# A change to a kernel

A Trainium2 kernel in raw Bass. Each change is traced through the code before it is run; then its result is given, and at the end why.

## The inputs

From the reference program:

~~~python
kernel_name = 'mk_decoder_preln_d1_seqx_r2_3ebc81'
~~~

The reference program's inputs, by name, type and shape:

~~~text
x: float32 [4, 2048, 512]
ctx_1024: float32 [4, 77, 512]
L0_attn_log_dt: float32 [64]
L0_attn_log_Lambda_real: float32 [64]
L0_attn_Lambda_imag: float32 [64]
L0_attn_V: complex64 [64, 64]
L0_attn_Vinv: complex64 [64, 64]
L0_xattn_Wq: float32 [512, 512]
L0_xattn_Wk: float32 [512, 512]
L0_xattn_Wv: float32 [512, 512]
L0_xattn_Wo: float32 [512, 512]
L0_ffn_W_exp: float32 [512, 2048]
L0_ffn_b_exp: float32 [2048]
L0_ffn_up_weights: float32 [11, 1024, 2, 2]
L0_ffn_up_bias: float32 [2048]
L0_ffn_down_weights: float32 [11, 1024, 2, 2]
L0_ffn_W_con: float32 [2048, 512]
L0_ffn_b_con: float32 [512]
L0_ffn_down_bias: float32 [512]
~~~

## The kernel

This version passes the check below. Parts that the changes do not touch are left out, as marked.

~~~python
import concourse.bass as bass
from concourse import mybir
from contextlib import ExitStack
import math
def decoder_layer(nc, x, ctxT, log_dt, log_re, lam_im, vt, vinv, wqT, wkT, wvT, woT, wexpT, bexp, upbias,
                  lo_up, lo_dn, hi_up, hi_dn, wcon, bcon, dbias, ident_in, out):
    F32, F32R, I32 = mybir.dt.float32, mybir.dt.float32r, mybir.dt.int32
    ALU = mybir.AluOpType
    ACT = mybir.ActivationFunctionType
    AX = mybir.AxisListType
    P = 128
    NB, S, D = x.shape
    HS = vt.shape[0]
    L = ctxT.shape[2] // x.shape[0]
    HID = wexpT.shape[0]
    NH = 16
    HD = D // NH
    KC = D // P
    HPC = P // HD
    CK = HPC * L
    LP = L + L % 2
# ... lines 22 to 25 left out
    VW = [2 * HD, HPC * HD, HPC * HD]
    V_AT = [0, VW[0], VW[0] + VW[1], sum(VW)]
    assert 2 * L <= P + L and 2 * P < CK <= 2 * P + KB
    MC = HID // P
    LOS = 7
    HIS = 4
    LOW = lo_up.shape[1]
    GT = 512
    LG = P // MC
    XS = 5
    STAGES = 8
    T = GT // P
    NG = NB * S // GT
# ... lines 39 to 49 left out
    x1_d = nc.dram_tensor("x1_scratch", [NB * S, D], F32).ap()
    x2_d = nc.dram_tensor("x2_scratch", [NB * S, D], F32).ap()
    x1_st = x1_d.rearrange("(t g p) d -> g p t d", t=NB, p=P)
    x1_ld = x1_d.rearrange("(g t p) d -> g p t d", t=T, p=P)
# ... lines 54 to 63 stand in the diff
    WB, RING, GR = 2, 7, 4
    wup_d = nc.dram_tensor("wup_scratch", [P, UNITS, 2, HW], F32).ap()
    wdn_d = nc.dram_tensor("wdn_scratch", [P, UNITS, 2, HW], F32).ap()
    raw = lambda a: a.bitcast(F32)
    rows = lambda w: w.rearrange("(k p) n -> p k n", p=P)
    base = -(-nc.sbuf_base // 64) * 64
    class Region:
        def __init__(self, at):
            self.at = at
        def put(self, name, shape, dt):
            size = 4 * math.prod(shape[1:])
            t = nc.alloc_sbuf_tensor_at(name, shape, dt, offset=self.at)
            self.at += -(-size // 32) * 32
            return t
    keep = Region(base)
    ident = keep.put("ident", [P, P], F32)
    up_b = keep.put("up_b", [P, MC], F32)
# ... lines 81 to 93 left out
    after_keep = keep.at
    r1 = Region(after_keep)
    xa = r1.put("xa", [P, XS, T, D], F32)
# ... lines 97 to 103 stand in the diff
    xt1l = r1.put("xt1l", [P, 2, KC, GT], F32R)
    rh = r1.put("rh", [P, NB * HS], F32R)
    rl = r1.put("rl", [P, NB * HS], F32R)
    wb_at = r1.at
    xg = r1.put("xg", [P, MC, D], F32)
    yd = nc.alloc_sbuf_tensor_at("yd", [P, MC, D], F32, offset=wb_at)
    wgd_at = r1.at
    wgd = r1.put("wgd", [P, LOW], F32)
# ... lines 112 to 114 left out
    while len(stage_at) < STAGES:
        stage_at.append(r1.at)
        r1.at += 4 * D
# ... lines 118 to 129 stand in the diff
    ktl = rs.put("ktl", [P, KC, NB * L], F32R)
    assert rs.at <= after_keep + 4 * 3 * T * D
# ... lines 132 to 143 stand in the diff
    vi_s = rt.put("vi_s", [HS, HS, 2], F32)
    vr, vi, avr, avi, avn, t0, t1 = (rt.put(n, [HS, HS], F32) for n in ("vr", "vi", "avr", "avi", "avn", "t0", "t1"))
    ur2, ui2, un2 = (rt.put(n, [HS, 2, HS], F32) for n in ("ur2", "ui2", "un2"))
# ... lines 147 to 163 stand in the diff
    wqh = r2.put("wqh", [P, KC, D], F32R)
    wq_raw = nc.alloc_sbuf_tensor_at("wq_raw", [P, KC, D], F32, offset=r2.at)
# ... lines 166 to 199 left out
    X = r3.put("X", [P, 2 * T, D], F32)
    rawx = r3.put("rawx", [P, 4, 2, GT], F32)
    spots = []
    for at, end in ((after_keep, after_keep + 4 * T * D), (r3.at, es_end)):
# ... lines 204 to 212 left out
    U = nc.alloc_sbuf_tensor_at("U", [P, 4, GT], F32, offset=after_keep + 4 * T * D)
    before = spots[-1] + 8 * GT
# ... lines 215 to 221 left out
    for at, end in ((r3.at, nc.sbuf_usable_end), (before, ring_at), (after_keep + 8 * T * D, free_first)):
        at = -(-at // 32) * 32
# ... lines 224 to 227 left out
    for at in spots[2 * PROD:]:
        places += [at, at + 4 * GT]
    assert len(places) >= 4 * HC
    G = [[nc.alloc_sbuf_tensor_at(f"G{q}_{c}", [P, GT], F32, offset=places[4 * c + q]) for c in range(HC)] for q in range(4)]
    ob2 = nc.alloc_sbuf_tensor_at("ob2", [P, D], F32, offset=places[4 * HC - 1])
    lo_at = [MC * (2 ** (s + 1) - 2) for s in range(LOS + 1)]
    tup = wgu[:, lo_at[LOS - 1]:lo_at[LOS]]
    tdn = wgd[:, lo_at[LOS - 1]:lo_at[LOS]]
    with ExitStack() as ctx:
        def sem(name):
            return ctx.enter_context(nc.semaphore(name))
        ps = ctx.enter_context(nc.psum_tensor("ps", [P, 8, 512], F32))
        s5_loaded, ident_loaded, kctx_loaded, wv_loaded = (
            sem(n) for n in ("s5_loaded", "ident_loaded", "kctx_loaded", "wv_loaded"))
        lo_loaded = [sem("lo_up_loaded"), sem("lo_dn_loaded")]
# ... lines 243 to 249 stand in the diff
        kt_stored, v_stored = sem("kt_stored"), sem("v_stored")
        lo_step, tup_ready, tdn_ready = sem("lo_step"), sem("tup_ready"), sem("tdn_ready")
        bits_step, sel_step, path_ready, mq_ready = sem("bits_step"), sem("sel_step"), sem("path_ready"), sem("mq_ready")
        piece_pe, piece_act = sem("piece_pe"), sem("piece_act")
        stage_out = [sem(f"stage_out{i}") for i in range(STAGES)]
# ... lines 255 to 289 left out
        SLOTS, HI_SLOTS = 28, 24
# ... lines 291 to 297 left out
        UP_BANK = {A11: 0, S2: 1, S3: 2, A12: 0, S1: 3, A22: 2, S4: 3}
        DN_BANK = {A11: 0, S2: 2, S3: 4, A12: 0, S1: 2, A22: 4, S4: 2}
# ... lines 300 to 317 left out
        def after(eng, s, n):
            if not (isinstance(n, int) and n == 0):
                eng.wait_ge(s, n)
        class Link:
            def __init__(self, eng, s, n=0):
                self.eng, self.s, self.n = eng, s, n
            def __call__(self, ins, meanwhile=None):
                self.n = self.n + 1
                ins.then_inc(self.s, 1)
                if meanwhile:
                    meanwhile()
                self.eng.wait_ge(self.s, self.n)
        class Slots:
# ... lines 331 to 334 left out
            def done(self, ins, n):
                ins.then_inc(self.s, n - self.last)
# ... lines 337 to 349 left out
        assert [(h, c) for h, _, _, c, _ in pieces] == [(0, 0), (1, 0), (1, 1), (2, 1), (3, 1), (3, 2), (3, 2)]
        def split3(pe, bank, parts, first=True, last=True, go_on=False):
            n = 3 * len(parts)
            i = 0
            for ah, al, bh, bl in parts:
                for a, b in ((ah, bh), (ah, bl), (al, bh)):
# ... lines 356 to 367 stand in the diff
        def pieces_at(g, c):
            first, m = group_end(g) - PER_GROUP[g], PER_GROUP[g]
            return range(first + (m * c + 3) // KC, first + (m * c + m + 3) // KC)
# ... lines 371 to 374 left out
        def _(sp):
            for k, v in enumerate((log_dt, log_re, lam_im)):
                sp.dma_start(sm[:, k:k + 1], v).then_inc(s5_loaded, 16)
            sp.dma_start(vt_s[:, :, :], vt).then_inc(s5_loaded, 16)
            sp.dma_start(vi_s[:, :, :], vinv).then_inc(s5_loaded, 16)
# ... lines 380 to 389 stand in the diff
            load_x(0)
            wexp_v = wexpT.rearrange("(c p) n -> p c n", p=P)
            for q in range(4):
                sp.dma_start(xu[:, 4 * q:4 * q + 4, :], wexp_v[:, 4 * q:4 * q + 4, :]).then_inc(xu_loaded[q], 16)
                if q == 0:
                    load_x(1)
            sp.dma_start(be[:, :], bexp).then_inc(bias_loaded, 16)
            sp.dma_start(ubg[:, :], upbias.rearrange("(l j) c -> c l j", j=MC), allow_slow_non_contiguous=True).then_inc(bias_loaded, 16)
            sp.wait_ge(kv_lo, KC)
# ... lines 399 to 413 stand in the diff
            def load_v(b):
# ... lines 415 to 421 stand in the diff
                sp.wait_ge(x1_loaded, g * 16)
# ... lines 423 to 450 stand in the diff
                        if g and g + 4 < NG:
                            load_x(g + 4)
                        n = g - (NG - 3)
# ... lines 454 to 469 stand in the diff
            sp.wait_ge(v_zero, 1)
            load_v(0)
            sp.dma_start(wo_raw[:, :, :], rows(woT)).then_inc(wo_loaded, 16)
# ... lines 473 to 480 left out
            def turn(g):
                sp.wait_ge(x1_loaded, g * 16 + 32)
# ... lines 483 to 490 stand in the diff
                for to, m in ((first, c), (second, c + HC)):
                    sp.dma_start(to, d[m].rearrange("p (a n) -> p a n", a=2)).then_inc(wc_loaded, 16)
            def store_wc(n):
                sp.wait_ge(wc_lo, 2 * n + 2)
                if n < HC:
                    to = wup_d[:, PROD * n:PROD * (n + 1)]
                else:
                    to = wdn_d.rearrange("p (j k) h n -> p j k h n", k=HC)[:, :, n - HC]
                sp.dma_start(to[:, :, 0], raw(wc_h[:, :, :])).then_inc(wc_stored, 16)
                sp.dma_start(to[:, :, 1], wc_s[:, :, :]).then_inc(wc_stored, 16)
# ... lines 501 to 564 left out
        @block.gpsimd
        def _(pool):
# ... lines 567 to 575 stand in the diff
                        new = new.rearrange("p (c o l) -> p c o l", o=2, l=n)
                        old = old.rearrange("p (c l) -> p c l", l=n).unsqueeze(2).broadcast_to([P, MC, 2, n])
                    else:
                        new = new.rearrange("p (h o) -> p h o", o=2)
                        old = old.unsqueeze(2).broadcast_to([P, MC * n, 2])
                    ins = nc.gpsimd.tensor_tensor(new, new, old, ALU.mult)
                    if s < LOS - 1:
                        link(ins)
                    else:
                        ins.then_inc(ready, 1)
            low_paths(wgu, True, lo_loaded[0], tup_ready)
            nc.gpsimd.memset(mhalf[:, :], -0.5).then_inc(half_ready, 1)
            def rsqrt(n, read, count):
# ... lines 589 to 592 left out
                pool.wait_ge(ln_pow, n + 1)
                nc.gpsimd.tensor_tensor(nmr[:, :], nmean[:, :], rstd[:, :], ALU.mult).then_inc(ln_ready, 1)
# ... lines 595 to 615 stand in the diff
                        nc.gpsimd.memset(kh[:, b].bitcast(F32), 0.0)
                        nc.gpsimd.memset(kl[:, b].bitcast(F32), 0.0).then_inc(k_zero, 1)
            pool.wait_ge(s5_done, KC * NG)
            nc.gpsimd.memset(vh[:, :, :].bitcast(F32), 0.0)
            nc.gpsimd.memset(vl[:, :, :].bitcast(F32), 0.0)
            for e in es:
# ... lines 622 to 635 stand in the diff
                    e = es[t % 2][:, :, 0:CK].rearrange("p f (h k) -> p f h k", k=L)
                    r = rinv[:, t % 2, :].rearrange("p (f h) -> p f h", f=KC)
                    for f in range(KC):
                        mul = nc.gpsimd.tensor_tensor(e[:, f], e[:, f], r[:, f].unsqueeze(2).broadcast_to([P, HPC, L]), ALU.mult)
# ... lines 640 to 677 left out
        def _(act):
# ... lines 679 to 685 left out
            def apply(xs, xn, ready):
                for t in range(T):
                    ins = apply_tile(xs, xn, t)
                ins.then_inc(ready, 1)
# ... lines 690 to 696 left out
            def hi1_piece(g, c):
                act.wait_ge(t1_done, KC * g + c + 1)
                A(xt1h[:, g % 2, c, :], ps[:, c, :], ACT.Copy).then_inc(hi1_done, 1)
# ... lines 700 to 702 left out
            for f in range(KC):
                act.wait_ge(kv_pe, f + 1)
                A(kth[:, f, :], ps[:, 4 + f, 0:NB * L], ACT.Copy).then_inc(kv_hi, 1)
            act.wait_ge(r_zero, 1)
            for k in range(NB):
# ... lines 708 to 710 left out
                for h in range(min(2, NB - k)):
                    half = slice(h * HS, (h + 1) * HS)
                    hi = A(rh[half, (k + h) * HS:(k + h + 1) * HS], ps[half, k, 0:HS], ACT.Copy, scale=2.0)
# ... lines 714 to 732 stand in the diff
                apply(x1[:, g % 4], xn2, xn2_ready)
            def hi_pre(out, n):
# ... lines 735 to 741 stand in the diff
                        if g + 1 < NG:
# ... lines 743 to 745 left out
                    if g == NG - 2 and c == 1:
                        act.wait_ge(wq_loaded, 16)
                        act.wait_ge(x1_stored, 16 * (NG - 4))
                        A(wqh[:, :, :], wq_raw[:, :, :], ACT.Copy, scale=SCALE).then_inc(wq_hi, 1)
# ... lines 750 to 781 left out
            def attn_act(g, has):
# ... lines 783 to 833 left out
                if g == NG:
# ... lines 835 to 837 left out
                    act.wait_ge(wc_stored, 32 * NG)
# ... lines 839 to 846 stand in the diff
                exp(2)
# ... lines 848 to 852 left out
                if isinstance(g, int) and g == 0:
                    act.wait_ge(wo_loaded, 16)
                    A(woh[:, :, :], wo_raw[:, :, :], ACT.Copy).then_inc(wo_hi, 1)
            attn_loop(act, attn_act)
            def gelu(p, c, q, i, chunk, src=None):
# ... lines 858 to 860 left out
                A(dst, dst if src is None else src, ACT.Gelu, bias=up_b[:, chunk:chunk + 1]).then_inc(gelu_done, 1)
# ... lines 862 to 915 left out
        def _(dve):
# ... lines 917 to 964 left out
            def moments(n, others=(None,) * 4):
# ... lines 966 to 976 left out
                V.tensor_scalar(var_e[:, :], sq[:, :], 1.0 / D, EPS, ALU.mult, ALU.add).then_inc(ln_var, 1)
# ... lines 978 to 983 left out
            picks = Link(dve, sel_step)
            def bit_masks():
                dve.wait_ge(ident_loaded, 16)
                V.tensor_reduce(same[:, :], ident[:, :].rearrange("p (c l) -> p l c", l=LG), AX.X, ALU.add)
                for b in range(HIS):
                    cols = ident[:, :].rearrange("p (a v r) -> p v a r", v=2, r=LG << b)
                    for v in range(2):
                        ins = V.tensor_reduce(bits[:, b, v:v + 1], cols[:, v], AX.XY, ALU.add)
                ins.then_inc(bits_step, 1)
# ... lines 993 to 1046 stand in the diff
                dve.wait_ge(s5_pe, k + 1)
# ... lines 1048 to 1063 stand in the diff
                    half = slice(h * HS, (h + 1) * HS)
                    cols = slice((k + h) * HS, (k + h + 1) * HS)
                    lo = V.scalar_tensor_tensor(rl[half, cols], ps[half, k, 0:HS], 2.0,
                                                rh[half, cols].bitcast(F32), ALU.mult, ALU.subtract)
                lo.then_inc(r_lo, 1)
            def lo1_piece(g, c):
                dve.wait_ge(hi1_done, KC * g + c + 1)
                sub(xt1l[:, g % 2, c, :], ps[:, c, :], xt1h[:, g % 2, c, :]).then_inc(lo1_done, 1)
# ... lines 1072 to 1076 left out
            def spread2(g, tiles):
# ... lines 1078 to 1080 left out
                if tiles[-1] == T - 1:
                    ins.then_inc(ln_step, 1)
            def moments2(g):
                moments(NG + g)
            def lo_pre(out, hi, n):
                dve.wait_ge(pre_hi, n + 1)
                sub(out, ps[:, n % KC, :], hi).then_inc(pre_lo, 1)
# ... lines 1088 to 1155 left out
            def attn_dve(g, has):
# ... lines 1157 to 1228 left out
                lo_v(3)
                if g == NG:
# ... lines 1231 to 1238 stand in the diff
                lo_x(2)
                residual(0, -1)
# ... lines 1241 to 1266 left out
            add = lambda o, a, b: V.tensor_tensor(o, a, b, ALU.add)
# ... lines 1268 to 1381 left out
        def _(pe):
# ... lines 1383 to 1386 left out
            for f in range(KC):
                for k in range(KC):
                    mm = pe.matmul(ps[:, 4 + f, 0:NB * L], wk[:, k, f * P:(f + 1) * P], cT[:, k, :], start=(k == 0), stop=(k == KC - 1))
                mm.then_inc(kv_pe, 1)
            flat = lambda w: w[:, :, :].rearrange("q a p -> q (a p)")
            pe.wait_ge(s5_dve, 2)
            U = (flat(ur2), flat(ui2), flat(un2))
            pe.wait_ge(wv_loaded, 16)
            for k in range(NB):
                if k == 0:
                    two(ps[:, 0, 0:HS], U[0], vr[:, :], U[2], vi[:, :])
                    two(ps[0:HS, 0, 128:256], vr[:, :], U[0], vi[:, :], U[2])
                    mm = two(ps[0:HS, 0, 256:384], vr[:, :], U[1], vi[:, :], U[0])
                else:
                    pe.wait_ge(s5_dve, 3 + k)
                    wr, wi = wr2[k - 1][:, :], wi2[k - 1][:, :]
                    mm = two(ps[:, k, 0:HS], wr, avr[:, :], wi, avn[:, :])
                    if k < NB - 1:
# ... lines 1405 to 1413 stand in the diff
                    pe.wait_ge(xn1_ready, T * g + 2 * h + 2)
                    for b in range(2 * KC):
# ... lines 1416 to 1418 left out
                        mm = pe.transpose(ps[:, c, at:at + P], xn1[:, (h * 2 * KC + b) * P:(h * 2 * KC + b + 1) * P], ident[:, :])
                        if h == 1 and b % 2 == 1:
                            mm.then_inc(t1_done, 1)
            def out1(g, c):
# ... lines 1423 to 1425 left out
                for b in range(2):
                    for h in range(2):
# ... lines 1428 to 1430 left out
                        mm = split3(pe, ps[:, 4 + n % 2, out_at - w:out_at],
                                    [(xt1h[:, g % 2, c, sl], xt1l[:, g % 2, c, sl], rh[:, 0:w], rl[:, 0:w])],
                                    first=(h == 0), last=(h == 1))
                mm.then_inc(s5_done, 1)
            def piece(n):
                after(pe, piece_act, max(n - 1, 0))
                bank = ps[:, 6 + n % 2, :]
                if n < BL:
                    c = n - LU
                    if c == 0:
                        pe.wait_ge(tup_ready, 1)
# ... lines 1442 to 1477 stand in the diff
                for t in range(T):
                    mm = pe.transpose(bank[:, t * P:(t + 1) * P], xn2[:, t, c * P:(c + 1) * P], ident[:, :])
                return mm
            def query(bank, o):
                cols = slice(o * P, (o + 1) * P)
                return split3(pe, bank, [(wqh[:, k, cols], wql[:, k, cols], xt2h[:, k, :], xt2l[:, k, :]) for k in range(KC)])
# ... lines 1484 to 1490 stand in the diff
                else:
                    pe.wait_ge(xn2_ready, 1)
# ... lines 1493 to 1506 left out
            pe.wait_ge(piece_act, PIECES)
            def turn3(p, i, bank):
# ... lines 1509 to 1512 left out
                mm.then_inc(x3_pe, 1)
# ... lines 1514 to 1722 left out
    by_chunk = lambda v: f(v.reshape(hid // 128, 128).T)
# ... lines 1724 to 1757 left out
~~~

## The check

Each version is built for the chip and then run in the instruction-level simulator with its race detector on. The run must end, and the outputs must be finite and agree with the reference within bounds. A version can fail by a data race, a semaphore race, a deadlock, NaN or inf, wrong values, a read of memory that it has not written, or a refusal by the build. The simulator fills memory that was never written with NaN and refuses most reads of bytes that still belong to an earlier tile.

## Change 1, to the kernel above

~~~diff
--- before.py
+++ after.py
@@ -54,10 +54,14 @@
     x2_g = x2_d.rearrange("(g t p) d -> g p t d", t=T, p=P)
     out_g = out.rearrange("b s d -> (b s) d").rearrange("(g t p) d -> g p t d", t=T, p=P)
     kt_d = nc.dram_tensor("kt_scratch", [2, P, KC, NB * L], F32).ap()
-    v_d = nc.dram_tensor("v_scratch", [2, L, NB, D], F32).ap()
+    VT = -(-NB * L // P)
+    v_rows = [min(P, NB * L - P * i) for i in range(VT)]
+    v_d = nc.dram_tensor("v_scratch", [2, NB * L, D], F32).ap()
+    wl_d = nc.dram_tensor("wlow_scratch", [HID, D], F32).ap()
+    wh_d = nc.dram_tensor("whigh_scratch", [HID, D], F32).ap()
     wu_d = nc.dram_tensor("wu_scratch", [MC, P, D], F32).ap()
     wd_d = nc.dram_tensor("wd_scratch", [MC, P, D], F32).ap()
-    b_d = nc.dram_tensor("b_scratch", [P, MC], F32).ap()
+    b_d = [nc.dram_tensor(n, [4, D], F32).ap() for n in ("blow_scratch", "bhigh_scratch")]
     PROD, HC, HW = 7, MC // 2, D // 2
     UNITS = HC * PROD
     NP = NG // 2
@@ -97,7 +101,9 @@
     wa_at = r1.at
     xu = r1.put("xu", [P, MC, D], F32)
     yg = nc.alloc_sbuf_tensor_at("yg", [P, MC, D], F32, offset=wa_at)
-    mq = [r1.put(n, [P, MC, P], F32) for n in ("mq_up", "mq_dn")]
+    mq = [r1.put("mq_up", [P, MC, P], F32)]
+    mq_dn_at = r1.at
+    mq.append(r1.put("mq_dn", [P, MC, P], F32))
     xn1 = r1.put("xn1", [P, T * D], F32)
     xt1_at = r1.at
     xt1h = r1.put("xt1h", [P, 2, KC, GT], F32R)
@@ -118,12 +124,17 @@
     stage = [nc.alloc_sbuf_tensor_at(f"stage{i}", [P, D], F32, offset=at) for i, at in enumerate(stage_at)]
     paths = [r1.put(n, [P, MC, MC], F32) for n in ("path_up", "path_dn")]
     be = r1.put("be", [P, MC], F32)
-    blo = r1.put("blo", [P, MC], F32)
+    ubs = r1.put("ubs", [P, MC], F32)
     bg = r1.put("bg", [P, MC], F32)
     ubg = r1.put("ubg", [P, MC], F32)
     bits = r1.put("bits", [P, HIS, 2], F32)
     same = r1.put("same", [P, LG], F32)
-    assert r1.at <= nc.sbuf_usable_end
+    sel, tree = [], []
+    for m, n in enumerate(("up", "dn")):
+        sel.append([r1.put(f"sel_{n}{b}", [P, MC, 1 << (b if m == 0 else HIS - 1 - b), 2], F32) for b in range(HIS)])
+        tree.append([r1.put(f"tree_{n}{i}", [P, MC, 4 << i], F32) for i in range(2)])
+    print(r1.at, nc.sbuf_usable_end, base)
+    assert r1.at <= nc.sbuf_usable_end, (r1.at, nc.sbuf_usable_end)
     rs = Region(after_keep + 4 * T * D)
     cT = rs.put("cT", [P, KC, NB * L], F32)
     kth = rs.put("kth", [P, KC, NB * L], F32R)
@@ -132,12 +143,14 @@
     rs = Region(wb_at)
     wk = rs.put("wk", [P, KC, D], F32)
     wv = rs.put("wv", [P, KC, D], F32)
-    vsh = rs.put("vsh", [L, NB, D], F32R)
-    vsl = rs.put("vsl", [L, NB, D], F32R)
+    vsh = rs.put("vsh", [P, VT, D], F32R)
+    vsl = rs.put("vsl", [P, VT, D], F32R)
     assert rs.at <= wgd_at
     half_at = lambda t, i: xt1_at + 4 * KC * GT * (2 * t + i)
-    hw_at = [half_at(0, 1), after_keep]
-    hw = [nc.alloc_sbuf_tensor_at(n, [P, MC, HIS, MC // 2, 2, 2], F32, offset=at) for n, at in zip(("hw_up", "hw_dn"), hw_at)]
+    hw_up = nc.alloc_sbuf_tensor_at("hw_up", [P, MC, HIS, MC // 2, 2, 2], F32, offset=half_at(0, 1))
+    hw_dn = nc.alloc_sbuf_tensor_at("hw_dn", [P, MC, HIS, MC // 2, 2, 2], F32, offset=mq_dn_at)
+    rest = [hw_up] + [nc.alloc_sbuf_tensor_at(f"rest{i}", [P, MC, HIS, MC // 4 >> i, 2, 2], F32, offset=half_at(i % 2, 0))
+                      for i in range(HIS - 1)]
     rt = Region(half_at(1, 1))
     sm = rt.put("sm", [HS, 32], F32)
     vt_s = rt.put("vt_s", [HS, HS, 2], F32)
@@ -147,17 +160,6 @@
     wr2 = [rt.put(f"wr2_{k}", [HS, 2 * HS], F32) for k in range(NB - 1)]
     wi2 = [rt.put(f"wi2_{k}", [HS, 2 * HS], F32) for k in range(NB - 1)]
     assert rt.at <= half_at(1, 1) + 4 * KC * GT
-    sel, rest, tree = [], [], []
-    for m, n in enumerate(("up", "dn")):
-        rt = Region(half_at(m, 0))
-        other = rt.at
-        rt.at += 4 * MC * HIS * MC
-        sel.append([rt.put(f"sel_{n}{b}", [P, MC, 1 << (b if m == 0 else HIS - 1 - b), 2], F32) for b in range(HIS)])
-        rest.append([hw[m]] + [nc.alloc_sbuf_tensor_at(f"rest_{n}{i}", [P, MC, HIS, MC // 4 >> i, 2, 2], F32,
-                                                       offset=hw_at[m] if i % 2 else other)
-                               for i in range(HIS - 1)])
-        tree.append([rt.put(f"tree_{n}{i}", [P, MC, 4 << i], F32) for i in range(2)])
-        assert rt.at <= half_at(m, 0) + 4 * KC * GT
     r2 = Region(after_keep)
     x1 = r2.put("x1", [P, 4, T, D], F32)
     free_first = r2.at
@@ -243,7 +245,9 @@
         xu_loaded = [sem(f"xu_loaded{q}") for q in range(4)]
         bias_loaded, yg_loaded = sem("bias_loaded"), sem("yg_loaded")
         hw_loaded = [sem("hw_up_loaded"), sem("hw_dn_loaded")]
-        blo_stored, bg_loaded = sem("blo_stored"), sem("bg_loaded")
+        bg_loaded, ubs_loaded, upb_ready, pool_sel = sem("bg_loaded"), sem("ubs_loaded"), sem("upb_ready"), sem("pool_sel")
+        xg_loaded = [sem(f"xg_loaded{q}") for q in range(4)]
+        yd_loaded = [sem(f"yd_loaded{q}") for q in range(4)]
         s5_act, s5_dve, s5_pe = sem("s5_act"), sem("s5_dve"), sem("s5_pe")
         r_zero, r_hi, r_lo = sem("r_zero"), sem("r_hi"), sem("r_lo")
         kv_pe, kv_hi, kv_lo = sem("kv_pe"), sem("kv_hi"), sem("kv_lo")
@@ -356,12 +360,11 @@
                     mm = pe.matmul(bank, a, b, start=first and i == 0, stop=last and i == n - 1, skip_group_check=go_on)
                     i += 1
             return mm
-        LU, BL, UH, BH, DH, DL = 0, MC, MC + 1, 2 * MC + 1, 2 * MC + 2, 3 * MC + 2
-        PIECES = 4 * MC + 2
-        PER_GROUP = [6, 6, 5, 0, 4, 4, 4, 5, 4, 4, 4, 4, 0, 5, 5, 6]
+        LU, BL, UH, DH, BH, DL = 0, MC, MC + 4, 2 * MC + 4, 3 * MC + 4, 3 * MC + 8
+        PIECES = 4 * MC + 8
+        PER_GROUP = [6, 6, 4, 4, 4, 4, 4, 4, 4, 4, 4, 4, 4, 5, 5, 6]
         assert sum(PER_GROUP) == PIECES and len(PER_GROUP) == NG
-        staged = lambda n: n - (n > BL) - (n > BH)
-        stage_turns = lambda n: 16 * (staged(n) // STAGES)
+        stage_turns = lambda n, i: 16 * ((n - i + STAGES - 1) // STAGES)
         xslot = lambda g: (g + 3) % XS
         x_turns = lambda g: 16 * (g // XS + 1)
         group_end = lambda g: sum(PER_GROUP[:g + 1])
@@ -380,10 +383,9 @@
             sp.dma_start(ident[:, :], ident_in).then_inc(ident_loaded, 16)
             sp.dma_start(cT[:, :, :], ctxT).then_inc(kctx_loaded, 16)
             sp.dma_start(wk[:, :, :], rows(wkT)).then_inc(kctx_loaded, 16)
+            sp.dma_start(wv[:, :, :], rows(wvT)).then_inc(wv_loaded, 16)
             by_row = lambda w: w.rearrange("q s k e -> q (s k e)").unsqueeze(0).broadcast_to([MC, P, HIS * (MC // 2) * 4])
-            sp.dma_start(hw[0][:, :, :, :, :, :], by_row(hi_up)).then_inc(hw_loaded[0], 16)
-            sp.dma_start(hw[1][:, :, :, :, :, :], by_row(hi_dn)).then_inc(hw_loaded[1], 16)
-            sp.dma_start(wv[:, :, :], rows(wvT)).then_inc(wv_loaded, 16)
+            sp.dma_start(hw_up[:, :, :, :, :, :], by_row(hi_up)).then_inc(hw_loaded[0], 16)
             sp.dma_start(wgu[:, :], lo_up).then_inc(lo_loaded[0], 16)
             def load_x(g):
                 sp.dma_start(xa[:, xslot(g), :, :], x_g[g]).then_inc(x_loaded[xslot(g)], 16)
@@ -399,15 +401,17 @@
             sp.dma_start(kt_d[0], raw(kth[:, :, :])).then_inc(kt_stored, 16)
             sp.dma_start(kt_d[1], raw(ktl[:, :, :])).then_inc(kt_stored, 16)
             sp.dma_start(wgd[:, :], lo_dn).then_inc(lo_loaded[1], 16)
-            sp.wait_ge(path_ready, 2)
             load_x(2)
-            sp.wait_ge(kv_lo, KC + NB)
-            sp.dma_start(v_d[0], raw(vsh[:, :, :])).then_inc(v_stored, 16)
-            sp.dma_start(v_d[1], raw(vsl[:, :, :])).then_inc(v_stored, 16)
+            sp.wait_ge(kv_lo, KC + VT)
+            for hl, t in ((0, vsh), (1, vsl)):
+                full = NB * L // P
+                sp.dma_start(v_d[hl, 0:full * P].rearrange("(i p) n -> p i n", p=P), raw(t[:, 0:full, :])).then_inc(v_stored, 16)
+                sp.dma_start(v_d[hl, full * P:], raw(t[0:v_rows[full], full, :])).then_inc(v_stored, 16)
             sp.wait_ge(kt_stored, 32)
             load_x(3)
             load_x(4)
-            sp.wait_ge(v_stored, 32)
+            sp.dma_start(hw_dn[:, :, :, :, :, :], by_row(hi_dn)).then_inc(hw_loaded[1], 16)
+            sp.wait_ge(v_stored, 64)
             def load_k(b):
                 for hl, t in ((0, kh), (1, kl)):
                     sp.dma_start(raw(t[:, b % 2, :, 0:L]), kt_d[hl, :, :, b * L:(b + 1) * L]).then_inc(k_loaded, 16)
@@ -415,7 +419,7 @@
                 for hl, t in ((0, vh), (1, vl)):
                     for h, r, n, c, at in pieces:
                         to = V_AT[c] + h * HD
-                        src = v_d[hl, r:r + n, b, :].rearrange("k (f n) -> k f n", f=KC)
+                        src = v_d[hl, b * L + r:b * L + r + n, :].rearrange("k (f n) -> k f n", f=KC)
                         sp.dma_start(raw(t[at:at + n, :, to:to + HD]),
                                      src[:, :, h * HD:(h + 1) * HD]).then_inc(v_loaded, 16)
             def load_x1(g):
@@ -423,28 +427,45 @@
                 sp.dma_start(x1[:, g % 4, :, :], x1_ld[g]).then_inc(x1_loaded, 16)
             def piece_out(n):
                 sp.wait_ge(piece_act, n + 1)
-                if n == BL:
-                    sp.dma_start(b_d, blo[:, :]).then_inc(blo_stored, 16)
-                    sp.wait_ge(blo_stored, 16)
-                    sp.dma_start(bg[:, :], b_d.rearrange("(l j) c -> c l j", j=MC), allow_slow_non_contiguous=True).then_inc(bg_loaded, 16)
-                    return
-                if n == BH:
-                    return
-                src, out = stage[staged(n) % STAGES][:, :], stage_out[staged(n) % STAGES]
+                src, out = stage[n % STAGES], stage_out[n % STAGES]
                 if n < BL:
-                    c = n - LU
-                    sp.dma_start(xg[c * LG:(c + 1) * LG, :, :], src).then_inc(out, 16)
+                    sp.dma_start(wl_d[P * (n - LU):P * (n - LU + 1)], src[:, :]).then_inc(out, 16)
+                elif n < UH:
+                    sp.dma_start(b_d[0][n - BL:n - BL + 1], src[0:1, :]).then_inc(out, 16)
+                elif n < DH:
+                    sp.dma_start(wu_d[n - UH], src[:, :]).then_inc(out, 16)
                 elif n < BH:
-                    sp.dma_start(wu_d[n - UH], src).then_inc(out, 16)
+                    sp.dma_start(wh_d.rearrange("(p j) n -> j p n", j=MC)[n - DH], src[:, :]).then_inc(out, 16)
                 elif n < DL:
-                    sp.dma_start(yd[n - DH:P:MC, :, :], src).then_inc(out, 16)
+                    sp.dma_start(b_d[1][n - BH:n - BH + 1], src[0:1, :]).then_inc(out, 16)
                 else:
-                    to = wd_d.rearrange("j (c l) n -> c l j n", c=MC)
-                    sp.dma_start(to[n - DL], src).then_inc(out, 16)
+                    sp.dma_start(wd_d.rearrange("j (c l) n -> c l j n", c=MC)[n - DL], src[:, :]).then_inc(out, 16)
+            def staged(n):
+                for i, out in enumerate(stage_out):
+                    sp.wait_ge(out, stage_turns(n, i))
+            def regrouped(n):
+                if n == BL - 1:
+                    staged(BL)
+                    by_group = wl_d.rearrange("(p j) n -> p j n", j=MC)
+                    for q in range(4):
+                        sp.dma_start(xg[:, 4 * q:4 * q + 4, :], by_group[:, 4 * q:4 * q + 4, :]).then_inc(xg_loaded[q], 16)
+                    sp.dma_start(yg[:, :, :], wcon.rearrange("(p j) n -> p j n", j=MC)).then_inc(yg_loaded, 16)
+                elif n == UH + 3:
+                    staged(UH)
+                    sp.dma_start(bg[:, :], b_d[0].rearrange("a (q j) -> (a q) j", j=MC)).then_inc(bg_loaded, 16)
+                elif n == BH - 1:
+                    staged(BH)
+                    by_chunk = wh_d.rearrange("(c p) n -> p c n", p=P)
+                    for q in range(4):
+                        sp.dma_start(yd[:, 4 * q:4 * q + 4, :], by_chunk[:, 4 * q:4 * q + 4, :]).then_inc(yd_loaded[q], 16)
+                elif n == DL + 3:
+                    staged(DL)
+                    sp.dma_start(ubs[:, :], b_d[1].rearrange("a (q p) -> p (a q)", p=P), allow_slow_non_contiguous=True).then_inc(ubs_loaded, 16)
             for g in range(NG):
                 for c in range(KC):
                     for n in pieces_at(g, c):
                         piece_out(n)
+                        regrouped(n)
                     if c == 1:
                         if g:
                             stored(sp, x1_stored, g - 1)
@@ -454,16 +475,13 @@
                         if n in (0, 1):
                             after(sp, x1_loaded, n * 16)
                             sp.dma_start(x1[:, n, :, :], x1_ld[n]).then_inc(x1_loaded, 16)
-                    if (g, c) == (3, 0):
-                        sp.wait_ge(piece_pe, BL)
-                        sp.dma_start(yg[:, :, :], wcon.rearrange("(p j) n -> p j n", j=MC)).then_inc(yg_loaded, 16)
                 sp.wait_ge(x1_ready, KC * g + KC)
                 sp.dma_start(x1_st[g], xa[:, xslot(g), :, :]).then_inc(x1_stored, 16)
                 if g == 8:
                     sp.wait_ge(k_zero, 1)
                     load_k(0)
                 if g == 11:
-                    sp.wait_ge(piece_pe, DL)
+                    sp.wait_ge(piece_pe, BH)
                     sp.dma_start(wq_raw[:, :, :], rows(wqT)).then_inc(wq_loaded, 16)
             stored(sp, x1_stored, NG - 1)
             load_x1(2)
@@ -483,8 +501,8 @@
                 store_x2(g)
                 sp.dma_start(x1[:, (g + 2) % 4, :, :], x1_ld[g + 2]).then_inc(x1_loaded, 16)
             def load_wc(n):
-                for out in stage_out:
-                    sp.wait_ge(out, stage_turns(PIECES))
+                for i, out in enumerate(stage_out):
+                    sp.wait_ge(out, stage_turns(PIECES, i))
                 after(sp, wc_stored, 32 * n)
                 d, c = (wu_d, n) if n < HC else (wd_d, n - HC)
                 first, second = (wc_s[:, 0:3:2], wc_s[:, 3:6:2]) if n < HC else (wc_s[:, 0:4:3], wc_s[:, 2:6:3])
@@ -567,9 +585,9 @@
             nc.gpsimd.memset(rh[:, :].bitcast(F32), 0.0)
             nc.gpsimd.memset(rl[:, :].bitcast(F32), 0.0).then_inc(r_zero, 1)
             link = Link(pool, lo_step)
-            def low_paths(w, up, loaded, ready):
+            def low_paths(w, up, loaded, ready, stages=range(1, LOS)):
                 pool.wait_ge(loaded, 16)
-                for s in range(1, LOS):
+                for s in stages:
                     n = 2 ** s
                     old, new = w[:, lo_at[s - 1]:lo_at[s]], w[:, lo_at[s]:lo_at[s + 1]]
                     if up:
@@ -595,21 +613,56 @@
             rsqrt(0, xn1_ready, 0)
             def high_matrix(m):
                 pool.wait_ge(path_ready, m + 1)
-                if m == 0:
-                    out = mq[0][:, :, :].rearrange("p j (c l) -> p (j c) l", l=LG)
-                    path = paths[0][:, :, :].rearrange("p j c -> p (j c)").unsqueeze(2).broadcast_to([P, MC * MC, LG])
-                    eye = same[:, :].unsqueeze(1).broadcast_to([P, MC * MC, LG])
-                else:
-                    out = mq[1][:, :, :].rearrange("p j (l c) -> p j l c", l=LG)
-                    path = paths[1][:, :, :].unsqueeze(2).broadcast_to([P, MC, LG, MC])
-                    eye = same[:, :].unsqueeze(1).unsqueeze(3).broadcast_to([P, MC, LG, MC])
+                out = mq[m][:, :, :].rearrange("p j (c l) -> p (j c) l", l=LG)
+                path = paths[m][:, :, :].rearrange("p j c -> p (j c)").unsqueeze(2).broadcast_to([P, MC * MC, LG])
+                eye = same[:, :].unsqueeze(1).broadcast_to([P, MC * MC, LG])
                 nc.gpsimd.tensor_tensor(out, path, eye, ALU.mult).then_inc(mq_ready, 1)
-            low_paths(wgd, False, lo_loaded[1], tdn_ready)
+            picks = Link(pool, pool_sel)
+            def pick(out, first, second, b, shape):
+                mask = [bits[:, b, v:v + 1].unsqueeze(2) for v in range(2)]
+                if len(shape) == 4:
+                    mask = [m.unsqueeze(3) for m in mask]
+                nc.gpsimd.tensor_tensor(out, first, mask[0].broadcast_to(shape), ALU.mult)
+                picks(nc.gpsimd.tensor_tensor(second, second, mask[1].broadcast_to(shape), ALU.mult))
+                picks(nc.gpsimd.tensor_tensor(out, out, second, ALU.add))
+            def pick_down(b):
+                pool.wait_ge(bits_step, 1)
+                pool.wait_ge(hw_loaded[1], 16)
+                step, q = 1 << b, MC // 2 >> b
+                ends = [hw_dn[:, :, b, 0:MC // 2:step, v, :] for v in range(2)]
+                pick(sel[1][b][:, :, :, :], ends[0], ends[1], b, [P, MC, q, 2])
+                for s in range(b + 1, HIS):
+                    w = hw_dn[:, :, s].rearrange("p j q o i -> p j q (o i)")
+                    pick(w[:, :, 0:MC // 2:2 * step, :], w[:, :, 0:MC // 2:2 * step, :], w[:, :, step:MC // 2:2 * step, :], b, [P, MC, q // 2, 4])
+            def join_down():
+                n, first = 2, sel[1][HIS - 1][:, :, 0, :]
+                for s, out in zip(range(HIS - 2, -1, -1), (tree[1][0][:, :, :], tree[1][1][:, :, :], paths[1][:, :, :])):
+                    new = out.rearrange("p j (h i) -> p j h i", i=2)
+                    old = first.unsqueeze(3).broadcast_to([P, MC, n, 2])
+                    ins = nc.gpsimd.tensor_tensor(new, old, sel[1][s][:, :, :, :], ALU.mult)
+                    if s:
+                        picks(ins)
+                    first, n = out, 2 * n
+                pool.wait_ge(path_ready, 1)
+                ins.then_inc(path_ready, 1)
             rsqrt(1, xn1_ready, T)
             for g in range(NG - 1):
                 rsqrt(g + 2, xn1_ready, T * (g + 2))
-                if g < 2:
-                    high_matrix(g)
+                if g == 0:
+                    high_matrix(0)
+                if g == 1:
+                    low_paths(wgd, False, lo_loaded[1], tdn_ready, range(1, LOS - 1))
+                if g == 2:
+                    low_paths(wgd, False, lo_loaded[1], tdn_ready, range(LOS - 1, LOS))
+                if g == 3:
+                    pick_down(0)
+                if g == 4:
+                    pick_down(1)
+                    pick_down(2)
+                if g == 5:
+                    pick_down(3)
+                    join_down()
+                    high_matrix(1)
                 if g == 8:
                     pool.wait_ge(piece_pe, DH)
                     for b in range(2):
@@ -622,14 +675,17 @@
                 z = nc.gpsimd.memset(e[:, :, CK:CKP], 0.0)
             z.then_inc(v_zero, 1)
             pool.wait_ge(v_zero, 1)
+            pool.wait_ge(ubs_loaded, 16)
+            pool.wait_ge(bias_loaded, 32)
+            nc.gpsimd.tensor_tensor(up_b[:, :], ubs[:, :], ubg[:, :], ALU.add).then_inc(upb_ready, 1)
             def norm(g, has):
                 if not has(0):
                     return
                 if has(1):
                     rsqrt(NG + 1 + g, xn2_ready, g + 1)
                 if g == 0:
-                    for out in stage_out:
-                        pool.wait_ge(out, stage_turns(PIECES))
+                    for i, out in enumerate(stage_out):
+                        pool.wait_ge(out, stage_turns(PIECES, i))
                     nc.gpsimd.memset(pt2[:, :, :].bitcast(F32), 0.0).then_inc(p_zero, 1)
                 for t in range(T):
                     pool.wait_ge(rinv_ready, T * g + t + 1)
@@ -714,19 +770,18 @@
                 hi.then_inc(r_hi, 1)
                 if k == NB - 1:
                     apply1(0)
-                act.wait_ge(kv_pe, KC + k + 1)
-                A(vsh[:, k, :], ps[0:L, 4 + k, :], ACT.Copy).then_inc(kv_hi, 1)
+                if k < VT:
+                    act.wait_ge(kv_pe, KC + k + 1)
+                    A(vsh[0:v_rows[k], k, :], ps[0:v_rows[k], 4 + k, :], ACT.Copy).then_inc(kv_hi, 1)
             for c in range(KC):
                 hi1_piece(0, c)
             apply1(1)
             def piece_back(n):
                 act.wait_ge(piece_pe, n + 1)
                 bank = ps[:, 6 + n % 2, :]
-                if n in (BL, BH):
-                    ins = A(blo[:, :] if n == BL else up_b[:, :], bank[:, 0:MC], ACT.Copy)
-                else:
-                    after(act, stage_out[staged(n) % STAGES], stage_turns(n))
-                    ins = A(stage[staged(n) % STAGES][:, :], bank, ACT.Copy)
+                after(act, stage_out[n % STAGES], 16 * (n // STAGES))
+                rows = 1 if BL <= n < UH or BH <= n < DL else P
+                ins = A(stage[n % STAGES][0:rows, :], bank[0:rows], ACT.Copy)
                 ins.then_inc(piece_act, 1)
             def apply2(g):
                 act.wait_ge(ln_ready, NG + g + 1)
@@ -735,7 +790,6 @@
                 act.wait_ge(pre_pe, n + 1)
                 A(out, ps[:, n % KC, :], ACT.Copy).then_inc(pre_hi, 1)
             act.wait_ge(tup_ready, 1)
-            act.wait_ge(tdn_ready, 1)
             for g in range(NG):
                 for c in range(KC):
                     for d in {0: (0, 1), 1: (2, 3)}.get(c, ()):
@@ -839,8 +893,9 @@
                     for o in SPLIT_ORDER:
                         hi_x3(0, o)
                 if isinstance(g, int) and g == 0:
-                    for out in stage_out:
-                        act.wait_ge(out, stage_turns(PIECES))
+                    act.wait_ge(upb_ready, 1)
+                    for i, out in enumerate(stage_out):
+                        act.wait_ge(out, stage_turns(PIECES, i))
                     act.wait_ge(p_zero, 1)
                 hi_p(0, 0)
                 hi_x(2)
@@ -993,54 +1048,33 @@
             def pick(out, first, second, b):
                 picks(V.tensor_scalar(out, first, bits[:, b, 0:1], None, ALU.mult))
                 return V.scalar_tensor_tensor(out, second, bits[:, b, 1:2], out, ALU.mult, ALU.add)
-            def pick_bit(m, i):
-                b = HIS - 1 - i if m == 0 else i
-                cur, left = rest[m][i], HIS - i
+            def pick_up(i):
+                b = HIS - 1 - i
+                cur = rest[i]
                 if i == 0:
                     dve.wait_ge(bits_step, 1)
-                    dve.wait_ge(hw_loaded[m], 16)
-                if m == 0:
-                    ends = cur[:, :, b].rearrange("p j q o i -> p j (q o) i")
-                    last = pick(sel[m][b][:, :, :, :].rearrange("p j q o -> p j (q o)"), ends[:, :, :, 0], ends[:, :, :, 1], b)
-                else:
-                    for o in range(2):
-                        last = pick(sel[m][b][:, :, :, o], cur[:, :, b, :, 0, o], cur[:, :, b, :, 1, o], b)
-                if left > 1:
-                    to = rest[m][i + 1][:, :, :, :, :, :]
-                    if m == 0:
-                        part = cur[:, :, :, :, :, :].rearrange("p j s (h q) o i -> p (j s) h (q o i)", h=2)
-                        to = to.rearrange("p j s q o i -> p (j s) (q o i)")
-                    else:
-                        part = cur[:, :, :, :, :, :].rearrange("p j s (q h) o i -> p (j s q) h (o i)", h=2)
-                        to = to.rearrange("p j s q o i -> p (j s q) (o i)")
+                    dve.wait_ge(hw_loaded[0], 16)
+                ends = cur[:, :, b].rearrange("p j q o i -> p j (q o) i")
+                last = pick(sel[0][b][:, :, :, :].rearrange("p j q o -> p j (q o)"), ends[:, :, :, 0], ends[:, :, :, 1], b)
+                if b:
+                    part = cur[:, :, :, :, :, :].rearrange("p j s (h q) o i -> p (j s) h (q o i)", h=2)
+                    to = rest[i + 1][:, :, :, :, :, :].rearrange("p j s q o i -> p (j s) (q o i)")
                     last = pick(to, part[:, :, 0], part[:, :, 1], b)
                 picks(last)
-            def join(m):
-                n = 2
-                at = range(HIS) if m == 0 else range(HIS - 1, -1, -1)
-                first = sel[m][at[0]][:, :, 0, :]
-                outs = [tree[m][0][:, :, :], tree[m][1][:, :, :], paths[m][:, :, :]]
-                for s, out in zip(at[1:], outs):
-                    w = sel[m][s]
-                    if m == 0:
-                        new = out.rearrange("p j (o l) -> p j o l", o=2)
-                        old = first.unsqueeze(2).broadcast_to([P, MC, 2, n])
-                        w = w[:, :, :, :].rearrange("p j l o -> p j o l")
-                    else:
-                        new = out.rearrange("p j (h i) -> p j h i", i=2)
-                        old = first.unsqueeze(3).broadcast_to([P, MC, n, 2])
-                        w = w[:, :, :, :]
-                    ins = V.tensor_tensor(new, old, w, ALU.mult)
+            def join_up():
+                n, first = 2, sel[0][0][:, :, 0, :]
+                for s, out in enumerate((tree[0][0][:, :, :], tree[0][1][:, :, :], paths[0][:, :, :])):
+                    new = out.rearrange("p j (o l) -> p j o l", o=2)
+                    old = first.unsqueeze(2).broadcast_to([P, MC, 2, n])
+                    ins = V.tensor_tensor(new, old, sel[0][s + 1][:, :, :, :].rearrange("p j l o -> p j o l"), ALU.mult)
                     if 2 * n < MC:
                         picks(ins)
                     first, n = out, 2 * n
                 ins.then_inc(path_ready, 1)
             sub = lambda o, a, b: V.tensor_tensor(o, a, b.bitcast(F32), ALU.subtract)
             bit_masks()
-            for i in range(HIS):
-                pick_bit(0, i)
-            join(0)
             for f in range(KC):
+                pick_up(f)
                 dve.wait_ge(kv_hi, f + 1)
                 sub(ktl[:, f, :], ps[:, 4 + f, 0:NB * L], kth[:, f, :]).then_inc(kv_lo, 1)
             for k in range(NB):
@@ -1048,16 +1082,14 @@
                 if k < NB - 1:
                     V.tensor_copy(wr2[k][:, :], ps[0:HS, k, 128:128 + 2 * HS])
                     V.tensor_copy(wi2[k][:, :], ps[0:HS, k, 256:256 + 2 * HS]).then_inc(s5_dve, 1)
-                dve.wait_ge(kv_hi, KC + k + 1)
-                sub(vsl[:, k, :], ps[0:L, 4 + k, :], vsh[:, k, :]).then_inc(kv_lo, 1)
+                if k < VT:
+                    dve.wait_ge(kv_hi, KC + k + 1)
+                    n = v_rows[k]
+                    sub(vsl[0:n, k, :], ps[0:n, 4 + k, :], vsh[0:n, k, :]).then_inc(kv_lo, 1)
                 if k == 0:
-                    pick_bit(1, 0)
+                    join_up()
                 if k == 1:
                     stats1(0)
-                if k == 2:
-                    for i in range(1, HIS):
-                        pick_bit(1, i)
-                    join(1)
             for k in range(NB):
                 dve.wait_ge(r_hi, k + 1)
                 for h in range(min(2, NB - k)):
@@ -1231,8 +1263,8 @@
                     low_weights(g - 1, 0)
                     low_weights(g - 1, 1)
                 if isinstance(g, int) and g == 0:
-                    for out in stage_out:
-                        dve.wait_ge(out, stage_turns(PIECES))
+                    for i, out in enumerate(stage_out):
+                        dve.wait_ge(out, stage_turns(PIECES, i))
                     dve.wait_ge(p_zero, 1)
                 lo_p(0, 0)
                 shift(2)
@@ -1405,9 +1437,11 @@
                         two(ps[0:HS, k, 128:256], avr[:, :], wr, avn[:, :], wi)
                         mm = two(ps[0:HS, k, 256:384], avr[:, :], wi, avi[:, :], wr)
                 mm.then_inc(s5_pe, 1)
+                if k == VT:
+                    break
                 pe.wait_ge(kv_lo, k + 1)
                 for c in range(KC):
-                    mm = pe.matmul(ps[0:L, 4 + k, :], cT[:, c, k * L:(k + 1) * L], wv[:, c, :], start=(c == 0), stop=(c == KC - 1))
+                    mm = pe.matmul(ps[0:v_rows[k], 4 + k, :], cT[:, c, k * P:k * P + v_rows[k]], wv[:, c, :], start=(c == 0), stop=(c == KC - 1))
                 mm.then_inc(kv_pe, 1)
             def t1(g):
                 for h in range(2):
@@ -1442,36 +1476,39 @@
                     if c % 4 == 0:
                         pe.wait_ge(xu_loaded[c // 4], 16)
                     mm = pe.matmul(bank, tup[:, c * P:(c + 1) * P], xu[:, c, :], start=True, stop=True)
-                elif n == BL:
-                    pe.wait_ge(bias_loaded, 32)
-                    for c in range(MC):
-                        mm = pe.matmul(bank[:, c:c + 1], tup[:, c * P:(c + 1) * P], be[:, c:c + 1], start=True, stop=True)
-                elif n < BH:
+                elif n < UH:
+                    if n == BL:
+                        pe.wait_ge(bias_loaded, 32)
+                    for i in range(4):
+                        c = 4 * (n - BL) + i
+                        mm = pe.matmul(bank[0:1, i * P:(i + 1) * P], be[:, c:c + 1], tup[:, c * P:(c + 1) * P], start=True, stop=True)
+                elif n < DH:
                     j = n - UH
                     if j == 0:
                         pe.wait_ge(mq_ready, 1)
-                        for out in stage_out:
-                            pe.wait_ge(out, stage_turns(UH))
-                    for k in range(KC):
-                        cols = slice(k * P, (k + 1) * P)
+                    if j % 4 == 0:
+                        pe.wait_ge(xg_loaded[j // 4], 16)
+                    for i in range(KC):
+                        cols = slice(i * P, (i + 1) * P)
                         mm = pe.matmul(bank[:, cols], xg[:, j, cols], mq[0][:, j, :], start=True, stop=True)
-                elif n == BH:
-                    pe.wait_ge(bg_loaded, 16)
-                    pe.matmul(bank[:, 0:MC], ident[:, :], ubg[:, :], start=True, stop=True)
-                    for j in range(MC):
-                        mm = pe.matmul(bank[:, j:j + 1], mq[0][:, j, :], bg[:, j:j + 1], start=False, stop=True, skip_group_check=True)
-                elif n < DL:
+                elif n < BH:
                     j = n - DH
                     if j == 0:
                         pe.wait_ge(mq_ready, 2)
                         pe.wait_ge(yg_loaded, 16)
                     mm = pe.matmul(bank, mq[1][:, j, :], yg[:, j, :], start=True, stop=True)
+                elif n < DL:
+                    if n == BH:
+                        pe.wait_ge(bg_loaded, 16)
+                    for i in range(4):
+                        j = 4 * (n - BH) + i
+                        mm = pe.matmul(bank[0:1, i * P:(i + 1) * P], bg[:, j:j + 1], mq[0][:, j, :], start=True, stop=True)
                 else:
                     c = n - DL
                     if c == 0:
                         pe.wait_ge(tdn_ready, 1)
-                        for out in stage_out:
-                            pe.wait_ge(out, stage_turns(DL))
+                    if c % 4 == 0:
+                        pe.wait_ge(yd_loaded[c // 4], 16)
                     mm = pe.matmul(bank, tdn[:, c * P:(c + 1) * P], yd[:, c, :], start=True, stop=True)
                 mm.then_inc(piece_pe, 1)
             def turn2(bank, c):
@@ -1484,7 +1521,7 @@
             pe.wait_ge(ident_loaded, 16)
             pe.wait_ge(r_lo, NB)
             t1(0)
-            pe.wait_ge(kv_lo, KC + NB)
+            pe.wait_ge(kv_lo, KC + VT)
             for g in range(NG):
                 if g + 1 < NG:
                     t1(g + 1)
~~~

### Trace

1. Hunks in order.
 - DRAM: `v_d` flat, new `wl_d`, `wh_d`, two-part `b_d`.
 - SBUF: `mq_dn_at`; `ubs` for `blo`; `sel`/`tree` into `r1`; `vsh`/`vsl` as [P, VT, D]; `hw_dn` onto `mq_dn`; `rest` at halves (0,0)/(1,0).
 - Semaphores: `xg_loaded`, `yd_loaded`, `ubs_loaded`, `upb_ready`, `pool_sel`.
 - Piece order LU, BL, UH, DH, BH, DL; `PER_GROUP`; `stage_turns(n, i)`.
 - SP: `wv` and `hw_dn` loads moved, `path_ready` wait dropped, `regrouped` added.
 - Pool: down picks, `join_down`, `low_paths(wgd)` moved to g = 1 and 2, `up_b` add.
 - ACT: V copies per 128 rows; `act.wait_ge(tdn_ready, 1)` removed.
 - DVE: `pick_up`, `join_up`. PE: V matmuls by rows, new bias and high pieces.

2. Sizes. KC = 4, T = 4, so D = 512 and P = 128. NG = 16 comes from `len(PER_GROUP) == NG`. `hw_up` has 4 picks over KC trips; `2 * HS` fills 128:256, so HS = 64. LG = P // MC and the four `xu` quarters give MC = 16, LG = 8. `x1_st` puts t = NB beside T, so NB = 4. With 256 < 4L, the piece list fits L near 77: NB*L = 308, VT = 3, v_rows = [128, 128, 52].

3. Piece numbers: LU 0, BL 16, UH 20, DH 36, BH 52, DL 56, total 72. `PER_GROUP` sums 12 + 44 + 16 = 72 over 16 entries. Group ends are 6, 12, 16, 20, ..., 36 (g 7), 40, 44, 48, 52 (g 11), 56, 61, 66, 72. `stage_turns(16, 0)` = 32 and `stage_turns(16, 7)` = 32: two uses each. For 20, i = 3 gives 48 and i = 4 gives 32, as expected. The staging counts close.

4. V path. PE k = 0, 1, 2 waits `kv_lo, k + 1`, so bank 4+k is free; `break` at k = 3. ACT and DVE guard with `k < VT`. SP waits `kv_lo, KC + VT` = 7, then issues four stores and waits 64. `v_d[hl, 256:]` has 52 rows, matching `t[0:52, 2, :]`. `load_v` reads row b*L + r. `vsl` ends at 8192*2 + 6144*2 = 28672, below the 32768 of `xg`. Sound.

5. Is anything unordered on slots 0 to 2 of `xa`? `load_x(2)` takes slot 0, which `hw_dn` has left. Slots 1 and 2 hold `cT`, `kth`, `ktl`; their loads follow `kv_lo` 7 and `kt_stored` 32. Closed.

6. `pick_up`: i = 0..3 gives b = 3..0; `rest[i]` has q = 8, 4, 2, 1 = 1 << b. Writes go (0,1) to (0,0) to (1,0) to (0,0), never onto the source. ACT writes `xt1h[:, 0]` only after `t1_done`, which needs `r_lo`, later in DVE's program. `join_up` sees n = 2, 4, 8 against `sel[0][1..3]`. Closed.

7. `pick_down`: b = 0 uses q = 8, rows 0:8:1; the carry takes 0,2,4,6 and 1,3,5,7, four each = q // 2. b = 2 takes 0 and 4; b = 3 carries nothing. Masks are [P,1,1,1] broadcast. Each second product and sum is waited through `picks`, as the Trainium skill's GPSIMD page asks where Pool data passes between instructions. `join_down` makes 4, 8, 16 columns. Its `path_ready` increment comes after `high_matrix(0)` has waited for 1, so DVE's increment is ordered first. `high_matrix(1)` overwrites `hw_dn` only after `path_ready` 2.

8. Regrouping. `xg` is read from `wl_d` after `staged(16)`; `v_stored` 64 frees `wk`, `wv`, `vsh`. `yg` over `xu` follows `piece_act` 16, past all LU reads. `yd` over `xg` follows `piece_act` 52, past UH. `bg` follows `staged(20)`, `ubs` follows `staged(56)`. In b_d[0] the flat index p*16 + j matches `(a q) j`. Closed.

9. Now the removed `act.wait_ge(tdn_ready, 1)`. ACT never reads `tdn`; PE does, with its own wait at DL. After that wait ACT starts `piece_back`, which writes `stage[n % STAGES]`. What did the wait guard? `stage_at` already holds entries before `while len(stage_at) < STAGES` adds fresh space. Those first entries are in lines left out, directly after `wgd` is placed. The low levels below `lo_at[6]` = 16*126 = 2016 words = 8064 bytes are dead once `tup` or `tdn` exists, which is three 2048-byte stages per matrix. The paired waits on `tup_ready` and `tdn_ready` are what such overlays need.

10. Does space speak to it? Known `r1` parts: xa 40960, xu 32768, mq 16384, xn1 8192, xt1 32768, rh/rl 2048, xg 32768, wgd and wgu 16256 each = 198400. Paths and small tiles 2368, new sel and tree 5376: 206144. Two fresh stages make 210240; five make 216384, above the roughly 208 KiB (212992) the Trainium skill's SBUF page gives, before `keep` is counted. So a version that builds has stages over both matrices. `keep` and the base are partly unseen, so an exact fit cannot be formed.

11. Timing under that overlay. Pieces 0..5 run in group 0 and 6..11 in group 1, so ACT fills all eight stages by then. Pool does `low_paths(wgd, ..., range(1, LOS - 1))` only at its g = 1, after `rsqrt(3, ...)`, and the last level at g = 2. ACT no longer waits for it, and no printed wait puts `lo_dn`'s DMA or those Pool reads before ACT's stage writes. Pool also writes levels up to `lo_at[6]` over stages that SP is storing. Before the change `tdn_ready` ordered both.

12. Another place: Pool clears `kh` after `piece_pe, DH` = 36. BH once lay before DH; it now reads `mq[0]` and `bg` at 52..55. Where `kh` lies is left out, so this stays open, though it also leans toward an unordered overwrite if `kh` covers `mq_up`.

13. Weighing: the counts, shapes and regrouped copies hold. The removed ACT wait is the strongest fault, since its only visible purpose is freeing `wgd`'s low levels for staging, and the Pool work behind it moved later. The expected first report is an unordered access between ACT's stage writes and the `wgd` load or Pool's low paths. Space is the second risk.

Verdict before the run: it fails with a data race (chance of passing: 17 in 100).

### Result

The version failed with a data race.

~~~text
RaceCondition: Single-core race (core 0)
WRITE(wgd_76) without proper synchronization with prior op READ(stage3_81) that updates stage_out3 to 16, but this WRITE only waited on stage_out3 >= 0. The prior op is SDMA packets on HWDGE queue of SP (qSPDynamicHW) engines 0,1,2,3,4,5,6,7,8,9,10,11,12,13,14,15 (#33 on engine 0).
Prior Instruction I-266 :  SP DMACopy wait:S[piece_act]>=4 out=[dt.float32@wlow_scratch_set+196608:[[512, 128], [1, 512]]] in=[dt.float32@stage3_81_set:[[512, 128], [1, 512]]] queue=qSPDynamicHW mode=Copy oob_is_err=True cce_op=AluOpType.bypass single_packet=False ant_dge_precooked=True  update:S[stage_out3]+=16
Current Instruction I-1939 :  PL TensorTensor wait:S[lo_dn_loaded]>=16 out=[dt.float32@wgd_76_set+32:[[4064, 128], [1, 64]]] in=[dt.float32@wgd_76_set+32:[[4064, 128], [1, 64]], dt.float32@wgd_76_set:[[4064, 128], [1, 32], [0, 2]]] op=AluOpType.mult  update:S[lo_step]++1
~~~

## Trying a fix

Steps 9 and 11 found this: Pool's I-1939 is the s = 1 level, writing `wgd` words 32 to 96, while SP's I-266 still reads `stage3`, piece 3 of group 0. `stage_out3 >= 0` means Pool never waited. Step 12's early `kh` clearing is mended alongside.

~~~diff
--- before.py
+++ after.py
@@ -478,5 +478,5 @@
                 sp.wait_ge(x1_ready, KC * g + KC)
                 sp.dma_start(x1_st[g], xa[:, xslot(g), :, :]).then_inc(x1_stored, 16)
-                if g == 8:
+                if g == 13:
                     sp.wait_ge(k_zero, 1)
                     load_k(0)
@@ -646,4 +646,5 @@
                 pool.wait_ge(path_ready, 1)
                 ins.then_inc(path_ready, 1)
+            low_paths(wgd, False, lo_loaded[1], tdn_ready)
             rsqrt(1, xn1_ready, T)
             for g in range(NG - 1):
@@ -651,8 +652,4 @@
                 if g == 0:
                     high_matrix(0)
-                if g == 1:
-                    low_paths(wgd, False, lo_loaded[1], tdn_ready, range(1, LOS - 1))
-                if g == 2:
-                    low_paths(wgd, False, lo_loaded[1], tdn_ready, range(LOS - 1, LOS))
                 if g == 3:
                     pick_down(0)
@@ -664,6 +661,6 @@
                     join_down()
                     high_matrix(1)
-                if g == 8:
-                    pool.wait_ge(piece_pe, DH)
+                if g == 12:
+                    pool.wait_ge(piece_pe, DL)
                     for b in range(2):
                         nc.gpsimd.memset(kh[:, b].bitcast(F32), 0.0)
@@ -791,4 +788,5 @@
                 A(out, ps[:, n % KC, :], ACT.Copy).then_inc(pre_hi, 1)
             act.wait_ge(tup_ready, 1)
+            act.wait_ge(tdn_ready, 1)
             for g in range(NG):
                 for c in range(KC):
~~~

Every `wgd` level now precedes `tdn_ready`, which ACT awaits before any stage write. Doing the levels before `rsqrt(1, ...)` avoids a cycle, since the wait needs only `rsqrt(0, ...)` and the `lo_dn` load. Clearing `kh` after piece 56, in group 12, likely protects `mq_up`; SP follows in group 13. Space is unchanged. Left-out overlays on `ubs` or `ubg`, read after the late memsets, are the chief remaining risk. Chance of passing: 62 in 100.

The patched version passed the check.

The pass bears out the race on `wgd`; the patched version was not run on a chip. Restoring ACT's wait and Pool's earlier call cures it, giving up the postponed `wgd` levels. "the wait needs only `rsqrt(0, ...)` and the `lo_dn` load" is too narrow: `low_paths(wgu, ...)` also comes first on Pool. Clearing `kh` later guesses at left-out lines, and no run tested it alone. "after piece 56" is one too many: `piece_pe` reaches 56 when piece 55 is done.

## Why change 1 failed

The deciding rule comes from the message and the code: a write to reused bytes must be ordered after the last use of what they held before. Before the change, ACT's wait on `tdn_ready` put each stage write, and hence each store, after the last `wgd` level.

The Trainium skill's overview says that engines run independently and that unsynchronised access to the same memory is a hazard, so a chip would be exposed too (not run).

The trace in hindsight. Steps 9 to 11 decided it: the removed wait, the dead 2016 words, the later Pool work. Step 11 even named the reported pair, "over stages that SP is storing".

Step 13 is false in "The expected first report is an unordered access between ACT's stage writes and the `wgd` load or Pool's low paths": the report pairs SP's DMA read with Pool's write.

Steps 9 and 10 inferred a left-out overlay from space; the result confirms it for `stage3`. Step 2's L near 77 was a guess.

Step 7 reads its GPSIMD page too widely: the page asks for a wait where one Q7 core reads partitions that another core wrote, while every operand of the picks starts at partition 0 and spans all 128.

Step 12's doubt stays open. The patched version waits for DL = 56 at g = 12, but whether `kh` covers what pieces 52 to 55 read is not printed.

To carry over. When a change drops an engine's wait on data that engine does not read, or moves the producer later, check whether the wait also kept writes to overlaid tiles off the producer's buffer. When pieces are renumbered, recheck waits that free memory by piece number.
